# A change to a kernel

A Trainium2 kernel in raw Bass. Each change is traced through the code before it is run; then its result is given, and at the end why.

## The inputs

From the reference program:

~~~python
kernel_name = 'mk_adaln_d1_jaxref_r8_700f6c'
~~~

The reference program's inputs, by name, type and shape:

~~~text
L0_attn_hidden_states: float32 [4, 1024, 128]
L0_attn_Wqkv: float32 [384, 128]
L0_attn_bqkv: float32 [384]
L0_attn_Wd: float32 [128, 128]
L0_attn_bd: float32 [128]
L0_ffn_Wq: float32 [512, 128]
L0_ffn_keys: float32 [4, 128, 2, 64]
L0_ffn_down_embed: float32 [2048, 128]
L0_ffn_up_embed: float32 [2048, 128]
L0_ffn_Wg: float32 [512, 128]
L0_ffn_Wu: float32 [512, 128]
L0_ffn_Wd: float32 [128, 512]
L0_c: float32 [4, 128]
L0_wmod: float32 [128, 768]
~~~

## The kernel

This version passes the check below. Parts that the changes do not touch are left out, as marked.

~~~python
import concourse.bass as bass
from concourse import mybir
from contextlib import ExitStack
F32 = mybir.dt.float32
BF16 = mybir.dt.bfloat16
U32 = mybir.dt.uint32
ALU = mybir.AluOpType
ACT = mybir.ActivationFunctionType
AX = mybir.AxisListType
B, S, D = 4, 1024, 128
P = 128
NI = S // P
H, HD = 16, 8
G2 = H // 2
SCALE = HD ** -0.5
EPS = 1e-5
INTER, RH, NKEY, NEXP, TOPK = 512, 4, 128, 2048, 8
HALF = 64
NB = 32
NC = P // NB
KR = 48
NCH = NEXP // NKEY
# ... lines 23 to 28 left out
C_ID, C_MASK, C_BONES = 0, P, 2 * P
# ... lines 30 to 35 left out
def constants():
# ... lines 37 to 41 left out
    hh, d, g2 = row // 64, row // 8 % 8, row % 8
    c[row, C_BONES + 2 * g2 + hh] = 1.0
# ... lines 44 to 51 left out
def adaln_block(nc, x, wqkv, bqkv, wd, bd, wq, keys, down, up, wg, wu, wd2, cc, wmod, cst_in, out):
    ctx = ExitStack()
    with ctx:
        def sb(name, shape, dt=F32, at=ctx):
            return at.enter_context(nc.sbuf_tensor(name, shape, dt))
# ... lines 57 to 60 left out
        qs_d = dram("qs_d", [B, 2, KR, G2, S], BF16)
        ks_d = dram("ks_d", [B, 2, KR, G2, S], BF16)
        ed_d = dram("ed_d", [4, P, G2, 2, P], F32)
        dT_d = dram("dT_d", [P, NCH, D], F32)
# ... lines 65 to 69 left out
        onesb = sb("onesb", [1, P], BF16)
        ones1 = sb("ones1", [1, P])
        a_all = sb("a_all", [P, B, NI, H, HD + 1])
        ident = cst[:, C_ID:C_ID + P]
        pb = [ctx.enter_context(nc.psum_tensor(f"pb{i}", [P, 1024], F32)) for i in range(4)]
        names = (
            "w_first", "w_in", "c_ready", "wt_ps", "wt_sb", "silu_c", "scb", "mod_ps", "mod_sb", "setup_dve", "bias_ps", "bcol_sb",
# ... lines 77 to 90 stand in the diff
            ins.then_inc(own, 1)
            eng.wait_ge(own, count[0])
        def run(parts):
            for _ in parts:
                pass
        def wait_alone(eng, what, value, passed):
            eng.wait_ge(s[what], value)
            eng.sem_inc(s[passed], 1)
        att = ExitStack()
        kall = sb("kall", [P, B, G2, S], BF16, at=att)
# ... lines 101 to 106 stand in the diff
        xin = sb("xin", [P, B, NI, D], at=prep)
        stage = sb("stage", [P, 5, S], at=prep)
        wnat = stage[:, :, :].rearrange("p f (t d) -> p (f t) d", d=D)
        wrow = sb("wrow", [1, 3 * D], at=prep)
        brow = sb("brow", [1, 4, P], at=prep)
        wvp = sb("wvp", [1, 3, 4, D], BF16, at=prep)
        onesk = sb("onesk", [2, S], BF16, at=prep)
# ... lines 114 to 128 left out
        dT = sb("dT", [P, NCH, D], at=over)
# ... lines 130 to 132 left out
        qm = sb("qm", [P, 2, 2, G2, P], BF16, at=att)
        ed = sb("ed", [P, 4, G2, 2, P], at=att)
        et = sb("et", [P, 2, 8, P], at=att)
        mraw = sb("mraw", [P, 2, 2, G2, 2], at=att)
        mfin = sb("mfin", [P, G2, 2], at=att)
        esub = sb("esub", [P, 2, 2, H], at=att)
        es = sb("es", [P, 2, 2, H], at=att)
        rts = sb("rts", [P, 4, P], at=att)
        rsb = sb("rsb", [P, 2, 2, H, HD + 1], at=att)
        rdn = sb("rdn", [P, 2, 2 * H], at=att)
        rdb = sb("rdb", [P, NB], at=att)
        rn = sb("rn", [P, 2, 2, H, HD], at=att)
        rr = sb("rr", [P, 2, H, HD], at=att)
        xb = cst[:, C_COS:C_COS + 2 * NB * NB].rearrange("p (e j i) -> p e j i", e=2, j=NB)
        zb = sb("zb", [P, 2, NB, NB], at=att)
        tb = sb("tb", [P, NB, NB], at=att)
        vt = sb("vt", [P, 2 * H, NB], at=att)
        att.close()
# ... lines 151 to 182 left out
        iotac = sb("iotac", [P, NCH, P // NT], BF16, at=ffn)
        grid = sb("grid", [P, B * RH * TOPK * TOPK], at=ffn)
        down_s = sb("down_s", [P, NCH, D], at=ffn)
        up_s = sb("up_s", [P, NCH, D], at=ffn)
        hotx = sb("hotx", [P, NT, NCH, P // NT], BF16, at=ffn)
        r4 = sb("r4", [P, 3, 2, NT, NCH, P // NT], BF16, at=ffn)
        hoty = sb("hoty", [P, 2, NT, NKEY], BF16, at=ffn)
        su = sb("su", [P, NCH, B, P], at=ffn)
# ... lines 191 to 206 left out
        for s_ in range(STEPS):
# ... lines 208 to 216 left out
        def chunk(s_, bb, n):
            return chunk_list.index((s_, bb, n))
        def slot(s_, bb, n):
            return chunk_at.index(chunk(s_, bb, n))
# ... lines 221 to 223 left out
        def blocks(i, n):
            res = []
            for k in range(4):
                for hh in range(2):
                    g2, j = (4 * n + k, i) if n < 2 else (4 * (n % 2) + k, (n - 2) // 2)
                    res.append((hh * 4 + k, g2, hh, j))
            return res
        def max_units(s_):
            i = block_of(s_)
            res = []
            for c0 in range(0, (i + 1) * P, 512):
# ... lines 235 to 237 left out
                res += [(g0, together, c0, w) for g0 in range(0, G2, together)]
# ... lines 239 to 242 left out
        for s_ in range(STEPS):
# ... lines 244 to 260 left out
        for s_ in range(STEPS):
            i = block_of(s_)
            for bb in range(2):
# ... lines 264 to 270 left out
                for at, n in mine:
                    ends = (at, n) == mine[-1]
                    sums_at[at].append((s_, bb, n, ends))
                    if n >= 2:
                        used_by.append(("r_done", 2 * s_ + bb + 1) if ends else ("av_done", 1 + sum(1 for u in used_by if u[0] == "av_done")))
# ... lines 276 to 288 left out
        def bank_free(eng, kind, which):
            at = turn_of[kind, which] - 2
            if at >= 0:
                if turns[at][0] == "e":
                    eng.wait_ge(s["exp_done"], turns[at][1] + 1)
# ... lines 294 to 298 left out
        at = 0
# ... lines 300 to 327 left out
        pick = ident.rearrange("p (q n) -> p q n", q=4)[:, :, 0:HD + 1]
        q_ld = ("q_ld0", "q_ld1")
        x_ld = ("x_ld0", "x_ld1")
        parts_st = (("q_st0", "q_st1"), ("k_st0", "k_st1"))
        ka_ld = ("ka_ld0", "ka_ld1")
        ed_st = ("ed_st0", "ed_st1")
        def edn(s_, bb):
            return 2 * (s_ % 2) + bb
        def spread_w(q):
            return pb[2][:, (q % 2) * 512:(q % 2) * 512 + 512].rearrange("p (j c g) -> p j c g", g=P // NT, c=NCH)
# ... lines 338 to 344 left out
        def _(sp):
            def ld(dst, src, group="w_in"):
                sp.dma_start(dst, src).then_inc(s[group], 16)
# ... lines 348 to 364 left out
            ld(wnat[:, 24:24 + NCH, :], down.rearrange("(c p) d -> p c d", p=P))
# ... lines 366 to 368 left out
            sp.wait_ge(s["c_ready"], 2)
            for hh in range(2):
                sp.dma_start(kall[64 * hh + KR:64 * hh + KR + 2, :, :, :].rearrange("p b g n -> p (b g) n"),
                             onesk[:, :].unsqueeze(1).broadcast_to([2, B * G2, S])).then_inc(s["k1_ld"], 16)
            sp.wait_ge(s["wt_sb"], (24 + NCH) // 4)
            sp.dma_start(dT_d, dT[:, :, :]).then_inc(s["dT_st"], 16)
            def load_qa(s_):
                i = block_of(s_)
                for bb in range(2):
                    for hh in range(2):
                        sp.dma_start(qa[64 * hh:64 * hh + KR, s_ % 2, bb, :, :], qs_d[batch(s_, bb), hh, :, :, i * P:(i + 1) * P]).then_inc(s[q_ld[s_ % 2]], 16)
            def load_pair(pr):
                sp.wait_ge(s[parts_st[0][pr]], 16 * 24)
                load_qa(pr)
                sp.wait_ge(s[parts_st[1][pr]], 16 * 24)
                for bb in range(2):
                    b = batch(pr, bb)
                    for hh in range(2):
                        sp.dma_start(kall[64 * hh:64 * hh + KR, b, :, 0:P], ks_d[b, hh, :, :, 0:P]).then_inc(s[ka_ld[pr]], 16)
            for b in range(B):
                for qk, dst, order in ((0, qs_d, (0, 0, 1, 1, 0, 2)), (1, ks_d, (0, 1, 0, 1, 2, 0))):
                    sp.wait_ge(s["parts"], 2 * b + qk + 1)
                    for hh in range(2):
                        for r, part in enumerate(order):
                            sp.dma_start(dst[b, hh, r * HD:(r + 1) * HD, :, :].rearrange("d g s -> (d g) s"),
                                         qkp[64 * hh:64 * hh + 64, qk, part, :]).then_inc(s[parts_st[qk][b // 2]], 16)
                    if (b, qk) == (2, 0):
                        sp.wait_ge(s["c_ready"], 5)
                        load_pair(0)
            load_pair(1)
            for b in range(B):
                for hh in range(2):
                    sp.dma_start(kall[64 * hh:64 * hh + KR, b, :, P:S], ks_d[b, hh, :, :, P:S]).then_inc(s["kb_ld"], 16)
            for s_ in range(STEPS):
                if s_ + 2 < STEPS:
# ... lines 404 to 410 stand in the diff
                for bb in range(2):
                    sp.wait_ge(s[ed_st[bb]], 16 * (s_ + 1))
                    for c in range(NC):
                        sp.dma_start(xb[c * NB + bb * H:c * NB + (bb + 1) * H, s_ % 2, :, :],
                                     ed_d[edn(s_, bb), c * NB:(c + 1) * NB, :, :, c * NB:(c + 1) * NB].rearrange("j g e i -> (g e) j i")
                                     ).then_inc(s[x_ld[s_ % 2]], 16)
            sp.wait_ge(s["e_lg"], CHUNKS)
            for b in range(B):
                sp.dma_start(xs[:, b, 0:1, :], x[b, 0:P].rearrange("(i p) d -> p i d", p=P)).then_inc(s["xa_ld"], 16)
            sp.wait_ge(s["dT_st"], 16)
            sp.dma_start(down_s[:, :, :], dT_d).then_inc(s["tab_ld"], 16)
            sp.dma_start(up_s[:, :, :], up.rearrange("(c p) d -> p c d", p=P)).then_inc(s["tab_ld"], 16)
            for b in range(B):
                sp.dma_start(xs[:, b, 1:NI, :], x[b, P:S].rearrange("(i p) d -> p i d", p=P)).then_inc(s["xr_ld"], 16)
            for i in range(NI):
                sp.wait_ge(s["out_ready"], i + 1)
                sp.dma_start(out[:, i * P:(i + 1) * P, :].rearrange("b p d -> p b d"), xs[:, :, i, :]).then_inc(s["out_st"], 16)
            sp.wait_ge(s["out_st"], 16 * NI)
        @block.gpsimd
        def _(g):
            nc.gpsimd.memset(ones1[:, :], 1.0).then_inc(s["c_ready"], 1)
            nc.gpsimd.memset(onesk[:, :], 1.0).then_inc(s["c_ready"], 1)
# ... lines 433 to 439 stand in the diff
            def clear_inverse(ss):
                if ss >= 2:
# ... lines 442 to 452 stand in the diff
                g.wait_ge(s[x_ld[par]], 16 * 2 * NC * (ss // 2 + 1))
                nc.gpsimd.tensor_tensor(xb[:, par, :, :], xb[:, par, :, :], rdb[:, :].unsqueeze(1).broadcast_to([P, NB, NB]), ALU.mult).then_inc(s["xb_ready"], 1)
            def right_side(ss):
                i, pr, par = block_of(ss), ss % 2, ss % 2
                to = rn[:, par, :, :, :]
                g.wait_ge(s["es_ready"], ss + 1)
                if ss >= 2:
                    g.wait_ge(s["px_done"], 4 * (ss - 1))
                lk(nc.gpsimd.tensor_tensor(to, a_all[:, 2 * pr:2 * pr + 2, i, :, 0:HD], es[:, par, :, :].unsqueeze(3).broadcast_to([P, 2, H, HD]), ALU.mult))
                g.wait_ge(s["r_evac"], 2 * ss + 2)
                lk(nc.gpsimd.tensor_tensor(to, to, rsb[:, par, :, :, 0:HD], ALU.add))
# ... lines 464 to 471 stand in the diff
        @block.scalar
        def _(a):
            a.wait_ge(s["w_first"], 16 * setup_in["w_first"])
            nc.scalar.activation(sc[:, :], cT[:, :], ACT.Silu).then_inc(s["silu_c"], 1)
            def weights_turned(n):
                a.wait_ge(s["wt_ps"], n + 1)
                to = wT[:, 4 * n:4 * n + 4, :] if n < 6 else dT[:, 4 * n - 24:4 * n - 20, :]
                nc.scalar.activation(to, pb[n % 4][:, 0:512].rearrange("p (t d) -> p t d", d=D), ACT.Copy).then_inc(s["wt_sb"], 1)
# ... lines 480 to 497 left out
            for n in range(1, (24 + NCH) // 4):
# ... lines 499 to 508 left out
            def exponents(k):
                s_, bb, n = chunk_list[k]
                a.wait_ge(s["e_lg"], k + 1)
                src = turn_bank("e", k)[:, :].rearrange("p (e k i) -> p e k i", e=2, k=4)
                if n < 2:
                    if n == 0 and s_ >= 2:
                        a.wait_ge(s["acc_done"], 3 * (s_ - 1))
                    dst = ed[:, edn(s_, bb), 4 * n:4 * n + 4, :, :].rearrange("p k e i -> p e k i")
# ... lines 517 to 521 left out
                nc.scalar.activation(dst, src, ACT.Exp, scale=SCALE).then_inc(s["exp_done"], 1)
# ... lines 523 to 554 left out
            def turn_normed(i):
                a.wait_ge(s["var2"], i + 1)
                nc.scalar.activation(sd2[:, :], rs2[:, :], ACT.Sqrt).then_inc(s["sd2"], 1)
                a.wait_ge(s["h2T_ps"], i + 1)
                nc.scalar.activation(h2T[:, :, :].rearrange("p b n -> p (b n)"), pb[0][:, 0:512], ACT.Copy).then_inc(s["h2T_sb"], 1)
            def gates(i, cs=range(4)):
                for c in cs:
                    a.wait_ge(s["gu_ps"], 4 * i + c + 1)
                    if c >= 2:
                        a.wait_ge(s["act"], 4 * i + c - 1)
                    nc.scalar.activation(sg[:, c % 2, :], pair(c)[:, 0:512], ACT.Silu).then_inc(s["sg"], 1)
            def queries(i):
# ... lines 567 to 583 stand in the diff
                if g_ in first:
                    diagonal_weights(first.index(g_))
                if chunk_at[g_] is not None:
                    exponents(chunk_at[g_])
                sums_out(g_)
                rows_solved(g_)
                sums_back(g_)
            sums_out(LAST)
            rows_solved(LAST)
            sums_back(LAST + 1)
            turn_attention(0)
            turn_normed(0)
            gates(0, (0, 1))
            solved(STEPS - 1, 0)
            gates(0, (2, 3))
            queries(0)
# ... lines 600 to 606 stand in the diff
                if i + 1 < NI:
# ... lines 608 to 615 stand in the diff
        def _(pe):
            mm = nc.tensor.matmul
            pe.wait_ge(s["w_first"], 16 * setup_in["w_first"])
            def turn_weights(n):
                for t in range(4):
                    last = mm(pb[n % 4][:, t * P:(t + 1) * P], wnat[:, 4 * n + t, :], ident, start=True, stop=True)
                last.then_inc(s["wt_ps"], 1)
# ... lines 623 to 625 left out
            for b in range(B):
                mm(pb[b][:, 0:512], scb[:, b, :], wm[:, 0:512], start=True, stop=True)
                mm(pb[b][:, 512:768], scb[:, b, :], wm[:, 512:768], start=True, stop=True).then_inc(s["mod_ps"], 1)
            pe.wait_ge(s["w_in"], 16 * setup_in["w_in"])
            for n in range(1, (24 + NCH) // 4):
# ... lines 631 to 637 left out
            pe.wait_ge(s["wt_sb"], (24 + NCH) // 4)
            for n in range(4):
                last = mm(pb[3][:, n:n + 1], brow[0:1, n, :], ones1[0:1, 0:1], start=True, stop=True)
            last.then_inc(s["bias_ps"], 1)
            def turn(b):
# ... lines 643 to 645 left out
                for t in range(NI):
                    last = mm(pb[0][:, t * P:(t + 1) * P], hn[:, t, :], ident, start=True, stop=True)
                last.then_inc(s["hT_ps"], 1)
            def project(b, qk):
                if qk == 0:
                    pe.wait_ge(s["hT_sb"], b + 1)
                if b or qk:
                    pe.wait_ge(s["rope"], 2 * (2 * b + qk))
                for w in range(2):
                    for half in range(2):
                        last = mm(pb[1 + w][:, half * 512:(half + 1) * 512], wp[:, 2 * qk + w, :], hT[:, half * 512:(half + 1) * 512], start=True, stop=True)
                last.then_inc(s["proj"], 1)
            def values(b):
# ... lines 659 to 662 left out
                for half in range(2):
                    for part in range(3):
                        mm(pb[3][:, half * 512:(half + 1) * 512], onesb[0:1, :], wvp[0:1, part, :, :].rearrange("a t d -> a (t d)"), start=part == 0, stop=False, skip_group_check=True)
                for t in range(NI):
                    last = mm(pb[3][:, t * P:(t + 1) * P], hT[:, t * P:(t + 1) * P], wT[:, 2, :], start=False, stop=True, skip_group_check=True)
                last.then_inc(s["v_ps"], 1)
            def diagonal_logits(b):
# ... lines 670 to 672 left out
                for t in range(NI):
                    last = mm(pb[0][:, t * H:(t + 1) * H], prod[:, t * P:(t + 1) * P], cst[:, C_BONES:C_BONES + H], start=True, stop=True)
# ... lines 675 to 686 left out
            def max_job(k):
                kind, s_, bb, u = jobs[k]
                i, par = block_of(s_), s_ % 2
# ... lines 690 to 694 left out
                if kind == "turn":
                    pe.wait_ge(s["mx_ready"], turns_of[k] + 1)
                    for g2 in range(G2):
                        last = mm(pb[0][:, g2 * P:(g2 + 1) * P], mx[:, g2, :], identb[:, :], start=True, stop=True)
                    last.then_inc(s["mT_done"], 1)
                    return
                if u == 0 and bb == 0:
                    pe.wait_ge(s[q_ld[par]], 64 * (s_ // 2 + 1))
                    if s_ == 0:
                        pe.wait_ge(s["k1_ld"], 32)
                    if s_ < 2:
                        pe.wait_ge(s[ka_ld[s_]], 16 * 4)
                    if s_ == 2:
                        pe.wait_ge(s["kb_ld"], 16 * 2 * B)
                g0, count, c0, w = max_units(s_)[u]
                last_block = c0 + w == (i + 1) * P
                for m in range(count):
                    for hh in range(2):
                        place = pb[0][:, hh * 512 + m * w:hh * 512 + (m + 1) * w]
                        last = mm(place, qa[64 * hh:64 * hh + KR, par, bb, g0 + m, :], kall[64 * hh:64 * hh + KR, batch(s_, bb), g0 + m, c0:c0 + w],
                                  start=True, stop=not last_block, skip_group_check=True)
                if last_block:
                    for m in range(count):
                        for hh in range(2):
                            last = mm(pb[0][:, hh * 512 + (m + 1) * w - P:hh * 512 + (m + 1) * w], identb[:, :], maskb[:, :], start=False, stop=True, skip_group_check=True)
                last.then_inc(s["max_lg"], 1)
            def scores(which):
                s_, bb, n = chunk_list[which]
                i, par = block_of(s_), s_ % 2
                if n == 0 or n == 2:
                    pe.wait_ge(s["qm_ready"], 2 * s_ + bb + 1)
                bank_free(pe, "e", which)
# ... lines 727 to 733 stand in the diff
                    pe.wait_ge(s["rT_sb"], 2 * s_ + bb + 1)
                    bank_free(pe, "r", 2 * s_ + bb)
                    to = turn_bank("r", 2 * s_ + bb)[:, 0:H * (HD + 1)].rearrange("p (g q d) -> p g q d", g=4, q=4)
                    for g4 in range(4):
                        last = mm(to[:, g4], rts[:, g4, :], pick, start=True, stop=True)
                    last.then_inc(s["rn_ps"], 1)
            started = set()
# ... lines 741 to 750 stand in the diff
                        pe.wait_ge(s["acur"], 8 * (s_ - 1))
                    for k, g2, hh, j in blocks(i, n):
                        h = 2 * g2 + hh
                        q = h % 4
                        if n < 2:
                            lhs, rhs = cst[:, C_DZ:C_DZ + HD + 1], ed[:, edn(s_, bb), g2, hh, :]
                        else:
                            lhs, rhs = a_all[:, batch(s_, bb), j, h, :], et[:, off(s_, bb, n) % 2, k, :]
                        last = mm(rT[32 * q:32 * q + HD + 1, h // 4, :], lhs, rhs, start=(s_, bb, q) not in started, stop=True, skip_group_check=True)
# ... lines 760 to 762 left out
                    elif n >= 2:
                        last.then_inc(s["av_done"], 1)
            def multiply_inverse(ss, c):
                rows = slice(c * NB, (c + 1) * NB)
                if c == 0:
                    pe.wait_ge(s["z_ready"], ss + 1)
                    wait_alone(pe, "rn_ready", ss + 1, "passed_pe")
                    if ss:
                        pe.wait_ge(s["acur"], 8 * ss)
                else:
                    wait_alone(pe, "rr_ready", 3 * ss + c, "passed_pe")
                for bb in range(2):
                    for h in range(H):
                        right = rr[rows, bb, h, :] if c else rn[rows, ss % 2, bb, h, :]
                        last = mm(px[tile_of(c, h % 2), bb, h, :], vt[rows, bb * H + h, :], right, start=True, stop=True, skip_group_check=True)
                last.then_inc(s["px_done"], 1)
            def add_known(ss, c):
                i = block_of(ss)
                done, to = slice(0, c * NB), slice(c * NB, (c + 1) * NB)
                wait_alone(pe, "acur", 8 * ss + 2 * c, "passed_pe")
                for bb in range(2):
                    for h in range(H):
                        last = mm(pacc[tile_of(c, h % 2), bb, h, :], ed[done, edn(ss, bb), h // 2, h % 2, to], a_all[done, batch(ss, bb), i, h, 0:HD],
                                  start=True, stop=True, skip_group_check=True)
# ... lines 787 to 793 left out
            def attention_out(i):
                pe.wait_ge(s["ac_ready"], i + 1)
                if i:
                    pe.wait_ge(s["su_sb"], NCH * i)
                for t in range(B):
                    last = mm(pb[0][:, t * P:(t + 1) * P], ac[:, t, :], ident, start=True, stop=True)
                last.then_inc(s["at_ps"], 1)
                pe.wait_ge(s["at_sb"], i + 1)
                for t in range(B):
                    mm(pb[0][:, 512 + t * P:512 + (t + 1) * P], aT[:, t, :], wT[:, 3, :], start=True, stop=False)
                    for part in range(3):
                        last = mm(pb[0][:, 512 + t * P:512 + (t + 1) * P], onesb[0:1, :], bdp[0:1, part, :], start=False, stop=part == 2)
                last.then_inc(s["y_ps"], 1)
            def turn_normed(i):
                pe.wait_ge(s["h2_ready"], i + 1)
                for t in range(B):
                    last = mm(pb[0][:, t * P:(t + 1) * P], h2[:, t, :], ident, start=True, stop=True)
                last.then_inc(s["h2T_ps"], 1)
            hx = h2T[:, :, :].rearrange("p b n -> p (b n)")
            def gates(i, cs=range(4)):
                pe.wait_ge(s["h2T_sb"], i + 1)
                for c in cs:
                    if c >= 2:
                        pe.wait_ge(s["act"], 4 * i + c - 1)
                    mm(pair(c)[:, 0:512], wT[:, 8 + c, :], hx, start=True, stop=True)
                    mm(pair(c)[:, 512:1024], wT[:, 12 + c, :], hx, start=True, stop=True).then_inc(s["gu_ps"], 1)
            def queries(i):
                pe.wait_ge(s["act"], 4 * i + 4)
                for c in range(4):
                    if c >= 2:
                        pe.wait_ge(s["q_sb"], 4 * i + c - 1)
                    mm(pb[0][:, (c % 2) * 512:(c % 2) * 512 + 512], wT[:, 4 + c, :], hx, start=True, stop=True).then_inc(s["q_ps"], 1)
            def similarities(i):
                pe.wait_ge(s["q_sb"], 4 * i + 4)
                for t in range(B):
                    if t >= 2:
                        pe.wait_ge(s["sim_red"], 4 * i + t - 1)
                    for q in range(2):
                        for h in range(RH):
                            c, e = 2 * q + h // 2, h % 2
                            last = mm(pair(t)[:, e * 512 + c * P:e * 512 + (c + 1) * P], qT[64 * e:64 * e + 64, c, t, :],
                                      wT[64 * e:64 * e + 64, 20 + c, :], start=True, stop=True)
                    last.then_inc(s["sim_ps"], 1)
                    yield
            def dense_half(i):
                if i >= 2:
                    pe.wait_ge(s["out_ready"], i - 1)
                for t in range(B):
                    for c in range(4):
                        mm(acc(i)[:, t, :], hid[:, c, t, :], wT[:, 16 + c, :], start=t == 0 and c == 0, stop=True, skip_group_check=True)
            def expert_gates(i):
                pe.wait_ge(s["sim_red"], 4 * i + 4)
                for c in range(NCH):
                    if c >= 2:
                        pe.wait_ge(s["su_sb"], NCH * i + c - 1)
                    mm(pb[0][:, (c % 2) * 512:(c % 2) * 512 + 512], down_s[:, c, :], hx, start=True, stop=True).then_inc(s["su_ps"], 1)
            def spread(i, t):
                n = B * i + t
                pe.wait_ge(s["r_ready"], 3 * (n + 1))
                pe.wait_ge(s["hot_y"], n + 1)
                for k in range(QT):
                    q = QT * n + k
                    if q >= 2:
                        pe.wait_ge(s["g_ready"], q - 1)
                    for j in range(NT // QT):
                        at = k * (NT // QT) + j
                        for part in range(3):
                            last = mm(spread_w(q)[:, j].rearrange("p c g -> p (c g)"), hoty[:, n % 2, at, :],
                                      r4[:, part, n % 2, at, :, :].rearrange("p c g -> p (c g)"), start=part == 0, stop=part == 2, skip_group_check=True)
                    last.then_inc(s["w_ps"], 1)
                    yield
            def expert_sum(i, t):
                pe.wait_ge(s["g_ready"], QT * (B * i + t + 1))
                for c in range(NCH):
                    if c == NCH // 2:
                        yield
# ... lines 870 to 875 stand in the diff
                        next(others, None)
                run(others)
            for k in prologue:
                max_job(k)
            for g_ in range(LAST):
                if chunk_at[g_] is not None:
                    scores(chunk_at[g_])
# ... lines 883 to 893 left out
            turn_normed(0)
            pe.wait_ge(s["exp_done"], CHUNKS)
# ... lines 896 to 910 left out
            run(alike)
            pe.wait_ge(s["rT_sb"], 2 * STEPS)
            dense_half(0)
            multiply_inverse(STEPS - 1, 3)
            pe.wait_ge(s["tab_ld"], 32)
            expert_gates(0)
            attention_out(1)
# ... lines 918 to 926 stand in the diff
                if more:
                    queries(i + 1)
                    alike = similarities(i + 1)
                    next(alike)
                    next(alike)
                between(spread(i, 3), expert_sum(i, 2))
                if more:
                    run(alike)
                    dense_half(i + 1)
                run(expert_sum(i, 3))
                if more:
                    expert_gates(i + 1)
# ... lines 939 to 941 left out
        def _(v):
# ... lines 943 to 949 left out
            def after(ins):
                ins.then_inc(s["dve"], 1)
                n[0] += 1
            def settled():
                v.wait_ge(s["dve"], n[0])
            def statistics(b):
                for t in range(NI):
                    after(V.bn_stats(st[:, t, :], xin[:, b, t, :]))
                settled()
                for t in range(NI):
                    after(V.bn_aggr(mv[:, t, :], st[:, t, :]))
                settled()
                V.tensor_scalar(rs[:, :], mv[:, :, 1], EPS, None, ALU.add).then_inc(s["var_ready"], 1)
            def normalise(b):
# ... lines 964 to 967 left out
                for t in range(NI):
                    after(V.tensor_scalar(hn[:, t, :], xin[:, b, t, :], mv[:, t, 0:1], rs[:, t:t + 1], ALU.subtract, ALU.mult))
                settled()
                lk(V.tensor_tensor(hn[:, :, :], hn[:, :, :], mod[:, b, 1:2, :].broadcast_to([P, NI, D]), ALU.mult))
                V.tensor_tensor(hn[:, :, :], hn[:, :, :], mod[:, b, 0:1, :].broadcast_to([P, NI, D]), ALU.add).then_inc(s["h_ready"], 1)
            v.wait_ge(s["w_first"], 16 * setup_in["w_first"])
            after(V.memset(onesb[:, :], 1.0))
            v.wait_ge(s["silu_c"], 1)
            V.tensor_copy(scb[:, :, :], sc[:, :].unsqueeze(2).broadcast_to([P, B, P])).then_inc(s["scb"], 1)
            statistics(0)
            v.wait_ge(s["wt_sb"], 1)
            for qk in range(2):
                src = wT[:, qk, :].rearrange("p (g e d) -> p e d g", g=G2, e=2)
                bsrc = wrow[0:1, qk * D:(qk + 1) * D].rearrange("p (g e d) -> p e d g", g=G2, e=2)
                for w in range(2):
                    dst = wp[:, 2 * qk + w, :].rearrange("p (e d g) -> p e d g", e=2, g=G2)
                    bdst = brow[0:1, 2 * qk + w, :].rearrange("p (e d g) -> p e d g", e=2, g=G2)
                    for dd, ss in ((dst, src), (bdst, bsrc)):
                        for e in range(2):
                            if w == 0:
                                after(V.tensor_copy(dd[:, e], ss[:, e]))
                            else:
                                after(V.tensor_copy(dd[:, e, 2:8], ss[:, e, 2:8]))
                                after(V.tensor_copy(dd[:, e, 0], ss[:, e, 1]))
                                after(V.tensor_copy(dd[:, e, 1], ss[:, e, 0]))
            settled()
            vrow = (wrow[0:1, 2 * D:3 * D], wrow[0:1, 0:D])
            for part in range(3):
                after(V.tensor_copy(wvp[:, part, :, :], vrow[part % 2].unsqueeze(1).broadcast_to([1, 4, D])))
                lk(V.tensor_copy(bdp[:, part, :], bdrow[:, part % 2, :]))
                if part < 2:
                    after(V.tensor_tensor(vrow[(part + 1) % 2], vrow[part % 2], wvp[:, part, 0, :], ALU.subtract))
                    lk(V.tensor_tensor(bdrow[:, (part + 1) % 2, :], bdrow[:, part % 2, :], bdp[:, part, :], ALU.subtract))
            v.sem_inc(s["setup_dve"], 1)
            v.wait_ge(s["mod_sb"], B)
            for m in (1, 4):
                after(V.tensor_scalar(mod[:, :, m, :], mod[:, :, m, :], 1.0, None, ALU.add))
# ... lines 1005 to 1010 stand in the diff
                lk(V.tensor_tensor(tmpm[:, :, :], tmpm[:, :, :], mod[:, :, m, :], ALU.max))
                lk(V.tensor_scalar(mod[:, :, m, :], mod[:, :, m, :], 0.0, 2.0, ALU.is_ge, ALU.mult))
                lk(V.tensor_scalar(mod[:, :, m, :], mod[:, :, m, :], -1.0, None, ALU.add))
                lk(V.tensor_tensor(mod[:, :, m, :], mod[:, :, m, :], tmpm[:, :, :], ALU.mult))
            v.wait_ge(s["bias_ps"], 1)
            lk(V.tensor_copy(bcol[:, :], pb[3][:, 0:4]))
# ... lines 1017 to 1020 left out
            for b in range(B):
# ... lines 1022 to 1024 left out
                for qk, res in ((0, qf), (1, kf)):
                    v.wait_ge(s["proj"], 2 * b + qk + 1)
                    V.scalar_tensor_tensor(t1[:, :], pb[1][:, :], bcol[:, 2 * qk:2 * qk + 1], cst[:, C_COS:C_COS + S], ALU.add, ALU.mult).then_inc(s["rope"], 1)
                    V.scalar_tensor_tensor(t2[:, :], pb[2][:, :], bcol[:, 2 * qk + 1:2 * qk + 2], cst[:, C_SIN:C_SIN + S], ALU.add, ALU.mult).then_inc(s["rope"], 1)
                    v.wait_ge(s["rope"], 2 * (2 * b + qk + 1))
                    lk(V.tensor_tensor(res[:, :], t1[:, :], t2[:, :], ALU.add))
                    if b:
                        v.wait_ge(s[parts_st[qk][(b - 1) // 2]], 16 * 12 * (1 + (b - 1) % 2))
                    lk(V.tensor_copy(qkp[:, qk, 0, :], res[:, :]))
                    lk(V.tensor_tensor(t1[:, :], res[:, :], qkp[:, qk, 0, :], ALU.subtract))
                    lk(V.tensor_copy(qkp[:, qk, 1, :], t1[:, :]))
                    V.tensor_tensor(qkp[:, qk, 2, :], t1[:, :], qkp[:, qk, 1, :], ALU.subtract).then_inc(s["parts"], 1)
                    v.wait_ge(s["parts"], 2 * b + qk + 1)
# ... lines 1038 to 1046 left out
            def max_job(k, meanwhile):
                kind, s_, bb, u = jobs[k]
                i, par = block_of(s_), s_ % 2
                if kind == "turn":
                    run(meanwhile)
                    v.wait_ge(s["mT_done"], turns_of[k] + 1)
                    V.tensor_tensor(qm[:, par, bb, :, :].rearrange("p g n -> p (g n)"), qa[:, par, bb, :, :].rearrange("p g n -> p (g n)"), pb[0][:, :],
# ... lines 1054 to 1072 left out
                lk(V.tensor_scalar(mrow[:, :, :, KR], mf, -1.0, None, ALU.mult))
                lk(V.scalar_tensor_tensor(mrow[:, :, :, KR + 1], mf, -1.0, mrow[:, :, :, KR], ALU.mult, ALU.subtract))
                eb = esub[:, par, bb, :].rearrange("p (g e) -> p g e", e=2)
# ... lines 1076 to 1078 left out
                lk(V.tensor_tensor(eb, lb, mrow[:, :, :, KR], ALU.add))
                V.tensor_tensor(eb, eb, mrow[:, :, :, KR + 1], ALU.add).then_inc(s["mx_ready"], 1)
            def begin_inverse(ss):
                par = ss % 2
# ... lines 1083 to 1087 left out
                lk(V.reciprocal(rdn[:, par, :].rearrange("p (b h) -> p b h", b=2), rsb[:, par, :, :, HD]))
                v.sem_inc(s["rd_ready"], 1)
                lk(V.transpose(rdb[:, :], rdn[:, par, :]))
                v.wait_ge(s["dve"], n[0])
                v.sem_inc(s["rdb_ready"], 1)
            def inverse(ss):
                par = ss % 2
                v.wait_ge(s["zb_ready"], ss + 1)
                v.wait_ge(s["xb_ready"], ss + 1)
                for j in range(NB - 1):
                    w, u = NB - 1 - j, j + 1
                    v.wait_ge(s["dve"], n[0])
                    V.tensor_tensor(tb[:, 0:u, 0:w], xb[:, par, j:j + 1, u:].broadcast_to([P, u, w]),
                                    zb[:, par, 0:u, j:j + 1].broadcast_to([P, u, w]), ALU.mult).then_inc(s["dve"], 1)
                    n[0] += 1
                    yield
                    v.wait_ge(s["dve"], n[0])
                    V.tensor_tensor(zb[:, par, 0:u, u:], zb[:, par, 0:u, u:], tb[:, 0:u, 0:w], ALU.add).then_inc(s["dve"], 1)
                    n[0] += 1
                    yield
# ... lines 1108 to 1112 left out
            def next_rows(ss, c):
                par = ss % 2
                rows = slice(c * NB, (c + 1) * NB)
                v.wait_ge(s["acc_done"], 3 * ss + c)
                for e in range(2):
                    lk(V.tensor_tensor(parity(rr[rows, :, :, :], e), parity(pacc[tile_of(c, e), :, :, :], e),
                                       rdn[rows, par, :].rearrange("p (b g e) -> p b g e", b=2, e=2)[:, :, :, e].unsqueeze(3).broadcast_to([NB, 2, G2, HD]), ALU.mult))
                V.tensor_tensor(rr[rows, :, :, :], rr[rows, :, :, :], rn[rows, par, :, :, :], ALU.add).then_inc(s["rr_ready"], 1)
# ... lines 1121 to 1148 left out
            def best_keys(i):
                for t in range(B):
                    wait_alone(v, "sim_ps", 4 * i + t + 1, "passed_dve")
# ... lines 1152 to 1156 left out
                    yield
# ... lines 1158 to 1163 left out
                    yield
                v.wait_ge(s["sim_red"], 4 * i + 4)
            def selection(i):
                TH = B * RH
                svx = sv[:, 0].rearrange("p t h k -> p (t h) k").unsqueeze(3).broadcast_to([P, TH, TOPK, TOPK])
                svy = sv[:, 1].rearrange("p t h k -> p (t h) k").unsqueeze(2).broadcast_to([P, TH, TOPK, TOPK])
# ... lines 1170 to 1181 left out
                V.tensor_tensor(wsub[:, :, :], scs[:, :, :], scs[:, :, 0:1].broadcast_to([P, TH, TOPK]), ALU.subtract).then_inc(s["sub_ready"], 1)
                yield
# ... lines 1184 to 1187 left out
                for q in range(2):
                    lk(V.tensor_tensor(picked[:, :, :], pabf[:, q:q + 1, :].broadcast_to([P, TOPK, TH * TOPK]), iotap[:, :, :], ALU.is_equal))
# ... lines 1190 to 1194 left out
                    yield
                lk(V.tensor_scalar(lastk[:, :], sel[:, 0, :], NCH - 0.5, float(NKEY - 1), ALU.is_ge, ALU.mult))
                lk(V.tensor_tensor(sel[:, 1, :], sel[:, 1, :], lastk[:, :], ALU.max))
                lk(V.tensor_scalar(sel[:, 0, :], sel[:, 0, :], float(NCH - 1), None, ALU.min))
# ... lines 1199 to 1201 left out
                lk(V.tensor_tensor(sel[:, 2, :].rearrange("p (m k) -> p m k", k=TOPK), wex[:, :, :],
                                   wrs[:, :].unsqueeze(2).broadcast_to([P, TH, TOPK]), ALU.mult))
# ... lines 1204 to 1208 left out
                lk(V.scalar_tensor_tensor(ix4[:, :, :], selT[:, 0, :].unsqueeze(2).broadcast_to(over_g), 1.0,
                                          cst[:, C_GRP:C_GRP + P // NT].unsqueeze(1).broadcast_to(over_g), ALU.add, ALU.mult))
                lk(V.tensor_copy(iy4[:, :, :], selT[:, 1, :].unsqueeze(2).broadcast_to([P, B * NT, 4])))
                lk(V.tensor_copy(w4[:, 0, :, :], selT[:, 2, :].unsqueeze(2).broadcast_to(over_g)))
                lk(V.tensor_tensor(wrest[:, 0, :], selT[:, 2, :], w4[:, 0, :, 0], ALU.subtract))
                lk(V.tensor_copy(w4[:, 1, :, :], wrest[:, 0, :].unsqueeze(2).broadcast_to(over_g)))
                lk(V.tensor_tensor(wrest[:, 1, :], wrest[:, 0, :], w4[:, 1, :, 0], ALU.subtract))
                lk(V.tensor_copy(w4[:, 2, :, :], wrest[:, 1, :].unsqueeze(2).broadcast_to(over_g)))
            def one_hots(i, t):
                m = B * i + t
                mine = slice(t * NT, (t + 1) * NT)
                shape = [P, NT, NCH, P // NT]
# ... lines 1221 to 1224 left out
                lk(V.tensor_tensor(hotx[:, :, :, :], ix4[:, mine, :].unsqueeze(2).broadcast_to(shape),
                                   iotac[:, :, :].unsqueeze(1).broadcast_to(shape), ALU.is_equal))
                yield
                keys = [P, NT, NKEY // 4, 4]
                V.tensor_tensor(hoty[:, m % 2, :, :].rearrange("p j (k e) -> p j k e", e=4), iy4[:, mine, :].unsqueeze(2).broadcast_to(keys),
                                iotab[:, :].rearrange("p (k e) -> p k e", e=4).unsqueeze(1).broadcast_to(keys), ALU.is_equal).then_inc(s["hot_y"], 1)
                yield
                for part in range(3):
                    V.tensor_tensor(r4[:, part, m % 2, :, :, :], hotx[:, :, :, :], w4[:, part, mine, :].unsqueeze(2).broadcast_to(shape), ALU.mult).then_inc(s["r_ready"], 1)
                    yield
            def weigh(i, t):
                if t == 0:
                    v.wait_ge(s["su_sb"], NCH * (i + 1))
                for k in range(QT):
# ... lines 1239 to 1242 left out
                    yield
            def between(quarters, others, each=1):
                for _ in quarters:
                    for _ in range(each):
                        next(others, None)
                run(others)
# ... lines 1249 to 1256 left out
            for g_ in range(LAST):
                def some(g_=g_):
                    if g_ in begin_at:
                        begin_inverse(begin_at[g_])
                    if g_ in inv_at:
                        ss, count = inv_at[g_]
                        for _ in range(count):
                            next(work[ss])
                            yield
# ... lines 1266 to 1296 left out
            lk(V.tensor_copy(iotap[:, :, :], cst[:, C_IOTA:C_IOTA + TOPK].unsqueeze(2).broadcast_to([P, TOPK, B * RH * TOPK])))
            run(selection(0))
# ... lines 1299 to 1301 left out
            lk(V.tensor_scalar(iotac[:, :, :], cst[:, C_IOTA:C_IOTA + NCH].unsqueeze(2).broadcast_to([P, NCH, P // NT]), 1.0, None, ALU.add))
            for i in range(NI):
                more = i + 1 < NI
                restart()
                run(one_hots(i, 0))
                if more:
                    attention_out(i + 1)
                between(weigh(i, 0), one_hots(i, 1))
                if more:
                    normed(i + 1)
                between(weigh(i, 1), one_hots(i, 2))
                if more:
                    gates(i + 1)
                between(weigh(i, 2), one_hots(i, 3))
                between(weigh(i, 3), best_keys(i + 1) if more else iter(()))
                if more:
                    rest = selection(i + 1)
                    next(rest)
                finish(i)
                if more:
                    run(rest)
def kernel(**inputs):
    import numpy as np
    import concourse.bacc as _bacc
    from concourse.bass_utils import run_bass_kernel_spmd as _run
# ... lines 1327 to 1336 left out
~~~

## The check

Each version is built for the chip and then run in the instruction-level simulator with its race detector on. The run must end, and the outputs must be finite and agree with the reference within bounds. A version can fail by a data race, a semaphore race, a deadlock, NaN or inf, wrong values, a read of memory that it has not written, or a refusal by the build. The simulator fills memory that was never written with NaN and refuses most reads of bytes that still belong to an earlier tile.

## Change 1, to the kernel above

~~~diff
--- before.py
+++ after.py
@@ -77,14 +77,14 @@
             "h_ready", "hT_ps", "hT_sb", "var_ready", "sd_ready", "proj", "rope", "parts", "q_st0", "q_st1", "k_st0", "k_st1", "prod_ready",
             "ld_ps", "ld_sb", "v_ps", "v_sb", "dT_st",
             "k1_ld", "ka_ld0", "ka_ld1", "kb_ld", "q_ld0", "q_ld1", "max_lg", "max_red", "mx_ready", "mT_done", "qm_ready", "es_ready",
-            "e_lg", "exp_done", "av_done", "ed_masked", "ed_st0", "ed_st1", "x_ld0", "x_ld1",
+            "e_lg", "exp_done", "av_done", "ed_st0", "ed_st1", "x_ld0", "x_ld1",
             "r_done", "rT_sb", "rn_ps", "r_evac",
             "rd_ready", "rdb_ready", "xb_ready", "zb_ready", "pool_link", "rn_ready", "z_ready", "px_done", "acur", "acc_done", "rr_ready",
             "xa_ld", "xr_ld", "tab_ld",
             "ac_ready", "at_ps", "at_sb", "y_ps", "h2_ready", "var2", "sd2", "h2T_ps", "h2T_sb", "gu_ps", "sg", "act",
             "mlp_ps", "q_ps", "q_sb", "sim_ps", "sim_red", "sub_ready", "ex_ready", "ivf_ready", "ivr_ready",
             "hot_y", "r_ready", "w_ps", "g_ready", "su_ps", "su_sb", "acc_ps", "out_ready", "out_st",
-            "dve", "passed_dve", "passed_pe", "passed_pool")
+            "dve", "passed_dve", "passed_pe")
         s = {n: sem(n) for n in names}
         def link(eng, ins, own, count):
             count[0] += 1
@@ -101,6 +101,7 @@
         ldg = sb("ldg", [P, B, NI, H], at=att)
         identb = sb("identb", [P, P], BF16, at=att)
         maskb = sb("maskb", [P, P], BF16, at=att)
+        ident4 = sb("ident4", [P, 4 * P], BF16, at=att)
         mx = sb("mx", [P, G2, P], BF16, at=att)
         qa = sb("qa", [P, 2, 2, G2, P], BF16, at=att)
         prep = ExitStack()
@@ -404,7 +405,7 @@
                     sp.wait_ge(s["qm_ready"], 2 * s_ + 2)
                     load_qa(s_ + 2)
                 for bb in range(2):
-                    sp.wait_ge(s["ed_masked"], 2 * s_ + bb + 1)
+                    sp.wait_ge(s["exp_done"], chunk(s_, bb, 1) + 1)
                     sp.dma_start(ed_d[edn(s_, bb)], ed[:, edn(s_, bb), :, :, :]).then_inc(s[ed_st[bb]], 16)
                 if s_ >= 2:
                     sp.wait_ge(s["z_ready"], s_ - 1)
@@ -433,7 +434,6 @@
             nc.gpsimd.memset(a_all[:, :, :, :, :], 1.0).then_inc(s["c_ready"], 1)
             nc.gpsimd.memset(mx[:, :, :], 0.0).then_inc(s["c_ready"], 1)
             nc.gpsimd.memset(qa[:, :, :, :, :], 0.0).then_inc(s["c_ready"], 1)
-            zero = g.to_reg(0.0)
             n = [0]
             def lk(ins):
                 link(g, ins, s["pool_link"], n)
@@ -442,11 +442,6 @@
                     g.wait_ge(s["z_ready"], ss - 1)
                 lk(nc.gpsimd.memset(zb[:, ss % 2, :, :], 0.0))
                 nc.gpsimd.memset(zb[:, ss % 2, :, :].rearrange("p k i -> p (k i)")[:, 0:NB * NB:NB + 1], 1.0).then_inc(s["zb_ready"], 1)
-            def mask(s_, bb):
-                wait_alone(g, "exp_done", chunk(s_, bb, 1) + 1, "passed_pool")
-                block_ed = ed[:, edn(s_, bb), :, :, :]
-                nc.gpsimd.affine_select(out=block_ed, in_=block_ed, compare_op=ALU.is_ge, fill=zero, base=0,
-                                        pattern=[[0, G2], [0, 2], [1, P]], channel_multiplier=-1).then_inc(s["ed_masked"], 1)
             def scaled(ss):
                 par = ss % 2
                 g.wait_ge(s["rdb_ready"], ss + 1)
@@ -464,8 +459,6 @@
                 g.wait_ge(s["rd_ready"], ss + 1)
                 nc.gpsimd.tensor_tensor(to, to, rdn[:, par, :].rearrange("p (b h) -> p b h", b=2).unsqueeze(3).broadcast_to([P, 2, H, HD]), ALU.mult).then_inc(s["rn_ready"], 1)
             for s_ in range(STEPS):
-                mask(s_, 0)
-                mask(s_, 1)
                 clear_inverse(s_)
                 scaled(s_)
                 right_side(s_)
@@ -567,17 +560,18 @@
                 for c in range(4):
                     a.wait_ge(s["q_ps"], 4 * i + c + 1)
                     nc.scalar.activation(qT[:, c, :, :].rearrange("p b n -> p (b n)"), pb[0][:, (c % 2) * 512:(c % 2) * 512 + 512], ACT.Copy).then_inc(s["q_sb"], 1)
-            def selection(i):
+            def indices_spread(i):
                 a.wait_ge(s["ivf_ready"], i + 1)
                 for q in range(2):
                     nc.scalar.activation(ivr[:, q, :, :].rearrange("p a (m k) -> p a m k", k=TOPK),
                                          ivf[:, q].rearrange("p m a -> p a m").unsqueeze(3).broadcast_to([P, TOPK, B * RH, TOPK]), ACT.Copy).then_inc(s["ivr_ready"], 1)
+            def exponentials(i):
                 a.wait_ge(s["sub_ready"], i + 1)
                 nc.scalar.activation(wex[:, :, :], wsub[:, :, :], ACT.Exp).then_inc(s["ex_ready"], 1)
-            def expert_gates(i):
+            def expert_gates(i, cs=range(NCH)):
                 if i:
                     a.wait_ge(s["acc_ps"], i)
-                for c in range(NCH):
+                for c in cs:
                     a.wait_ge(s["su_ps"], NCH * i + c + 1)
                     nc.scalar.activation(su[:, c, :, :].rearrange("p b n -> p (b n)"), pb[0][:, (c % 2) * 512:(c % 2) * 512 + 512], ACT.Silu).then_inc(s["su_sb"], 1)
             for g_ in range(LAST):
@@ -600,7 +594,8 @@
             solved(STEPS - 1, 1)
             solved(STEPS - 1, 2)
             solved(STEPS - 1, 3)
-            selection(0)
+            indices_spread(0)
+            exponentials(0)
             expert_gates(0)
             turn_attention(1)
             for i in range(NI):
@@ -608,8 +603,10 @@
                     turn_normed(i + 1)
                     gates(i + 1)
                     queries(i + 1)
-                    expert_gates(i + 1)
-                    selection(i + 1)
+                    indices_spread(i + 1)
+                    expert_gates(i + 1, range(4))
+                    exponentials(i + 1)
+                    expert_gates(i + 1, range(4, NCH))
                 if i + 2 < NI:
                     turn_attention(i + 2)
         @block.tensor
@@ -727,7 +724,10 @@
                 to = turn_bank("e", which)
                 for k, g2, hh, j in blocks(i, n):
                     last = mm(to[:, k * P:(k + 1) * P], kall[64 * hh:64 * hh + KR + 2, batch(s_, bb), g2, j * P:(j + 1) * P],
-                              qm[64 * hh:64 * hh + KR + 2, par, bb, g2, :], start=True, stop=True)
+                              qm[64 * hh:64 * hh + KR + 2, par, bb, g2, :], start=True, stop=n >= 2, skip_group_check=True)
+                if n < 2:
+                    for hh in range(2):
+                        last = mm(to[:, hh * 512:(hh + 1) * 512], maskb[:, :], ident4[:, :], start=False, stop=True, skip_group_check=True)
                 last.then_inc(s["e_lg"], 1)
             def sums_back(g_):
                 for s_, bb in back_at[g_]:
@@ -741,10 +741,7 @@
             def weighted_sums(g_):
                 for s_, bb, n, ends in sums_at[g_]:
                     i = block_of(s_)
-                    if n < 2:
-                        pe.wait_ge(s["ed_masked"], 2 * s_ + bb + 1)
-                    else:
-                        pe.wait_ge(s["exp_done"], chunk(s_, bb, n) + 1)
+                    pe.wait_ge(s["exp_done"], chunk(s_, bb, n) + 1)
                     if (s_, bb, 0) not in started and (s_ or bb):
                         pe.wait_ge(s["rT_sb"], 2 * s_ + bb)
                     if n == 2 * i and i and bb == 0:
@@ -870,6 +867,11 @@
                     last = mm(acc(i)[:, t, :], su[:, c, t, :], up_s[:, c, :], start=False, stop=True, skip_group_check=True)
                 if t == B - 1:
                     last.then_inc(s["acc_ps"], 1)
+            def normed_and_sum(i, more):
+                if more:
+                    turn_normed(i + 1)
+                    yield
+                yield from expert_sum(i, 0)
             def between(quarters, others):
                 for k, _ in enumerate(quarters):
                     if k % 2:
@@ -918,9 +920,7 @@
             for i in range(NI):
                 more = i + 1 < NI
                 run(spread(i, 0))
-                if more:
-                    turn_normed(i + 1)
-                between(spread(i, 1), expert_sum(i, 0))
+                between(spread(i, 1), normed_and_sum(i, more))
                 if more:
                     gates(i + 1)
                 between(spread(i, 2), expert_sum(i, 1))
@@ -1005,6 +1005,7 @@
             settled()
             normalise(0)
             after(V.tensor_copy(identb[:, :], ident))
+            after(V.tensor_copy(ident4[:, :].rearrange("p (k n) -> p k n", k=4), ident.unsqueeze(1).broadcast_to([P, 4, P])))
             after(V.tensor_copy(maskb[:, :], cst[:, C_MASK:C_MASK + P]))
             for m in (2, 5):
                 lk(V.tensor_scalar(tmpm[:, :, :], mod[:, :, m, :], -1.0, 0.25, ALU.mult, ALU.max))
~~~

### Trace

1. The hunks, in order.
 - Names: `ed_masked` and `passed_pool` go.
 - `ident4` [P, 512] BF16 is added under `att`, 1 KiB per partition.
 - SP: the store of `ed` waits on `exp_done` instead of `ed_masked`.
 - Pool: register `zero`, `mask` (the affine select over `ed`) and its two calls go.
 - ACT: `selection` splits into `indices_spread` and `exponentials`; `expert_gates` takes `cs`; the steady loop runs four gates before `exponentials`.
 - PE `scores`: block matmuls get `stop=n >= 2`; for n < 2, two 512-column matmuls of `maskb` by `ident4` follow with `start=False`.
 - PE `weighted_sums`: always waits on `exp_done`.
 - PE: `normed_and_sum` moves `turn_normed(i + 1)` inside the `between` of `spread(i, 1)`.
 - DVE: `ident4` is filled between `identb` and `maskb`.

2. Semaphores. Do users of the removed names remain? `ed_masked` was waited on by SP and PE and raised by Pool; all three places change. `passed_pool` was used only in `mask`. No printed line still uses either name.

3. SP store. The wait is `exp_done >= chunk(s_, bb, 1) + 1`. ACT takes chunks in list order and each `activation` increments on completion, so chunk (s_, bb, 1) done implies all earlier ones in the list. The full count of writers for g2 0..7 needs n = 0 and n = 1; if n = 0 precedes n = 1 in the list, both have landed. The list construction is left out, but the old `mask` waited for the same value before touching the whole block, so it already depended on that order. The PE wait is `chunk(s_, bb, n) + 1`, which covers exactly g2 4n..4n+3, the heads `blocks(i, n)` reads for n < 2. Ordered.

4. Reuse of `ed` slots. At s_ = 2, n = 0, ACT waits `acc_done >= 3`. That count follows the substitution of step 0, which needs `xb_ready`, hence `x_ld`, hence `ed_st` of step 0. The DMA read is finished before the overwrite. The removed Pool access takes one user away and adds none.

5. Pool without `mask`. `clear_inverse` has its own `z_ready` wait, `scaled` waits on `rdb_ready` and `x_ld`, `right_side` on `es_ready`, `px_done`, `r_evac`, `rd_ready`. None of those took its order from the mask. Closed.

6. `ident4` content. View `p (k n)` with k = 4 receives `ident` broadcast over k: four identities side by side, written whole through `after`, on the same DVE queue just before `maskb`. The following `lk` link on the DVE counter comes long before the attention stage. PE scores wait on `qm_ready`, raised much later by DVE after work that follows this write. So it is written before it is read. Operands are BF16 in SBUF, 128 partitions, 512 columns out: one PSUM bank each. Legal shape.

7. Orientation of the mask. A matmul computes lhsT.T @ rhs. `max_job` adds `identb.T @ maskb = maskb`, with query on partitions and key on columns. `scores` has key on partitions and query on columns, and adds `maskb.T @ I = maskb.T`. The removed select kept i - p >= 0, query at or after key, which is the transpose of the causal pattern. The value in `C_MASK` is in lines left out; orientation itself agrees.

8. PSUM flags in `scores`. `turn_bank` gives a [P, 1024] fp32 tensor: columns 0..511 are one 2 KiB bank, 512..1023 the next. `blocks(i, 0)` gives, in issue order, (0, g0, hh0), (4, g0, hh1), (1, g1, hh0), (5, g1, hh1), (2, ..), (6, ..), (3, ..), (7, ..). Bank 0 thus receives columns 0..127, 128..255, 256..383, 384..511, every one with `start=True`. Question: which written-bits are set when the mask matmul with `start=False` covers 0..511? The Trainium skill's PSUM page states that a first matmul clears the bits, not the data, of the whole 2 KiB bank on the quadrants it writes.
 - after k = 0: bits on 0..127.
 - after k = 1: only 128..255.
 - after k = 2: only 256..383.
 - after k = 3: only 384..511.
 So the mask matmul adds onto 384..511, and on 0..383 it overwrites the logits with `maskb.T` alone. Bank 1 behaves the same, and n = 1 repeats it for g2 4..7. Six of every eight heads lose their logits.

9. Does passing code contradict that? `max_job` uses the same pattern, several `start=True` regions in a bank followed by the mask with `start=False`. There the outcome is only a row maximum, used as a shift: `mrow` enters both `qm` and `esub`, so a maximum of zero on lost heads cancels in the softmax unless logits are extreme. It therefore proves nothing for the rule. `weighted_sums` does speak: `start=(s_, bb, q) not in started` starts once per 32-row quadrant, while the groups h // 4 = 1..3 write other columns of that bank with `start=False`. They would add onto stale sums from the previous turn unless the single start cleared the whole bank. `dense_half`, starting only at t == 0 and c == 0 for four 128-column outputs, relies on the same thing. The bank-wide clear is thus needed by the passing version.

10. Effect. On lost columns `exponents` computes exp(SCALE * 0) = 1 for kept entries (given a kept mask value of 0) and about 0 for masked ones. The true value is exp(SCALE * (logit - max)). `ed` feeds the denominators through `C_DZ`, the store to `ed_d`, `xb` and the inverse, and `add_known`; `es` and the off-diagonal `et` keep real values. Everything stays finite: denominators are at least 1. `skip_group_check=True` stands on these matmuls, so the group check does not apply to them.

11. Tail stage, PE. In `between(spread(i, 1), ...)` the first `next` comes at k = 1, reaching `turn_normed(i + 1)`, which waits `h2_ready`. The two quarters before it need `g_ready` only from `weigh(i, 0)`, and DVE issues `normed(i + 1)` before `weigh(i, 1)`. No cycle. `pb[0]` is not touched by `spread_w` (pb[2]).

12. Tail stage, ACT. `expert_gates(i + 1, range(4))` waits `acc_ps >= i + 1`, raised by `expert_sum(i, 3)`, and `su_ps`, for which PE needs `sim_red` and earlier `su_sb`. None waits on `ex_ready`. DVE's `finish(i)` likewise precedes the rest of selection and, by name, needs the same sum; its lines are left out. `exponentials` waits for `sub_ready`, raised before `finish`. `su_sb` still climbs in c order. No cycle in the printed lines.

13. Weighing. Synchronisation, the extra 1 KiB and the reordered tail close on the printed lines. The bank-wide clear in step 8 is met on every schedule from the first diagonal chunk. The remaining doubt is whether logits are so small that ones in their place stay within bounds; mixing ones with max-shifted values makes that unlikely. The forecast is finite outputs that differ from the reference.

Verdict before the run: it gives wrong values (chance of passing: 6 in 100).

### Result

The version failed with a data race.

~~~text
RaceCondition: Single-core race (core 0)
WRITE(dT) without proper synchronization with prior op WRITE(zb) which is Pool instruction #10, but this WRITE is only synchronized with Pool instructions through #4.
Prior Instruction I-555 :  PL Memset out=[dt.float32@zb_set:[[2048, 128], [1, 1024]]] mode=Const constant=0  update:S[pool_link]++1
Current Instruction I-835 : ACT Activation wait:S[wt_ps]>=7 out=[dt.float32@dT_set:[[2048, 128], [1, 512]]] in=[dt.float32@pb2_set:[[1024, 128], [1, 512]], 0, 1, 0] func=ActivationFunctionType.Copy  update:S[wt_sb]++1
~~~

## Trying a fix

The message says that Pool #10, the `zb` memset I-555, and ACT's `dT` write I-835 share bytes without order. I-835 waits only for `wt_ps` 7 and knows Pool through #4. `zb`, under `att`, likely reuses the space of `dT`. The removed `mask(0, 0)` and `mask(0, 1)` held Pool until `exp_done` reached `chunk(0, 1, 1) + 1`. `clear_inverse(0)` skips its `z_ready` wait, so it now runs during setup; step 5 missed this. Pool needs that `exp_done` wait back, before the memset; ordering ACT instead would let the memset damage live bytes. Step 8's fault is hidden behind the race: the last `start=True` of a bank clears the others' bits before the mask lands. Writing the mask first over all 512 columns, then accumulating the blocks, mends it.

~~~diff
--- before.py
+++ after.py
@@ -439,4 +439,5 @@
                 link(g, ins, s["pool_link"], n)
             def clear_inverse(ss):
+                g.wait_ge(s["exp_done"], chunk(ss, 1, 1) + 1)
                 if ss >= 2:
                     g.wait_ge(s["z_ready"], ss - 1)
@@ -723,10 +724,10 @@
                 bank_free(pe, "e", which)
                 to = turn_bank("e", which)
+                if n < 2:
+                    for hh in range(2):
+                        mm(to[:, hh * 512:(hh + 1) * 512], maskb[:, :], ident4[:, :], start=True, stop=False, skip_group_check=True)
                 for k, g2, hh, j in blocks(i, n):
                     last = mm(to[:, k * P:(k + 1) * P], kall[64 * hh:64 * hh + KR + 2, batch(s_, bb), g2, j * P:(j + 1) * P],
-                              qm[64 * hh:64 * hh + KR + 2, par, bb, g2, :], start=True, stop=n >= 2, skip_group_check=True)
-                if n < 2:
-                    for hh in range(2):
-                        last = mm(to[:, hh * 512:(hh + 1) * 512], maskb[:, :], ident4[:, :], start=False, stop=True, skip_group_check=True)
+                              qm[64 * hh:64 * hh + KR + 2, par, bb, g2, :], start=n >= 2, stop=True, skip_group_check=True)
                 last.then_inc(s["e_lg"], 1)
             def sums_back(g_):
~~~

The Pool wait restores the value that `mask(ss, 1)` waited for, so `zb` is cleared only after the first diagonal exponentials, and no diagonal exponential of that step needs Pool work that stands behind the wait. With the mask first, its start sets every bit of the bank and each block adds once. Risks remain in left-out lines: the magnitude at `C_MASK`, addresses moved by `ident4`, and the reordered tail on ACT. A pass is more likely than not. Chance of passing: 77 in 100.

The patched version passed the check.

The run confirms that the race is gone; it was not run on a chip. No run tested the mask-first hunk alone. The wait stands on every trip, though only trip 0 lacked order: later clears are ordered more than this race needs. "would let the memset damage live bytes" is false for `dT`: with ACT ordered after it, `dT` would overwrite cleared `zb`. `max_job` keeps the mask-last pattern where `count` exceeds 1.

## Why change 1 failed

Two names over the same SBUF bytes, used by different engines, need a semaphore path from the last use of one to the first write of the other; the message and the code give this rule. Before the change, Pool's place in its queue behind the two masks supplied that path for trip 0. Whether the wait also covers completion of the `dT_d` store is not settled by the printed lines. A chip could be harmed too, since the Trainium skill's overview says that the engines are independent: weights may overwrite an early memset before `inverse` reads `zb`, and a late one can zero weights before the store.

The trace in hindsight. Step 5 went wrong: "`clear_inverse` has its own `z_ready` wait" and "None of those took its order from the mask". The wait stands under `if ss >= 2`, so trips 0 and 1 have none; trip 1 is still held by the `r_evac` wait of `right_side(0)`, and trip 0 by nothing. The printed code showed `dT` under `at=over` and `zb` declared later under `att`, which makes shared bytes a question to ask. Step 13, "Synchronisation, the extra 1 KiB and the reordered tail close on the printed lines", inherits the error.

Steps 8 and 10 name a second, likely real fault. The first run stopped at the race and the patched version mends both, so wrong values alone were never seen.

To carry over. When a block with a wait is removed from an engine's queue, trace the first trips of what follows without the waits that guards such as `if ss >= 2` skip, and check each first write against tensors of closed or reused stacks that other engines or DMAs may still read or write.
